# A change to a kernel

A Trainium2 kernel in raw Bass. Each change is traced through the code before it is run; then its result is given, and at the end why.

## The inputs

From the reference program:

~~~python
kernel_name = 'mk_recurrent_d1_jaxref_r8_5989d0'
_drawn_inputs = setup_inputs
def setup_inputs(seed: int=0):
    np.random.seed(seed)
    _w = jnp.asarray
    def _L0_attn_setup():
        import jax, jax.numpy as jnp
        import numpy as np
        import math
        B, S, DM = (1, 256, 512)
        H, HKV, HD = (32, 8, 128)
        EPS = 1e-06
        NEG_INF = -1e+30
        def _alibi_slopes(n_heads: int) -> np.ndarray:
            start = 2 ** (-2 ** (-(math.log2(n_heads) - 3)))
            return np.array([start * start ** i for i in range(n_heads)], dtype=np.float32)
        def _rmsnorm(t, w):
            tf = t.astype(jnp.float32)
            inv = jax.lax.rsqrt(jnp.mean(tf * tf, axis=-1, keepdims=True) + EPS)
            return (tf * inv * w).astype(t.dtype)
        key = jax.random.key(seed)
        ks = jax.random.split(key, 5)
        std = 0.02
        return {'x': jax.random.normal(ks[0], (B, S, DM), dtype=jnp.float32), 'Wq': jax.random.normal(ks[1], (H * HD, DM), dtype=jnp.float32) * std, 'Wk': jax.random.normal(ks[2], (HKV * HD, DM), dtype=jnp.float32) * std, 'Wv': jax.random.normal(ks[3], (HKV * HD, DM), dtype=jnp.float32) * std, 'Wo': jax.random.normal(ks[4], (H * HD, DM), dtype=jnp.float32).T * (std / math.sqrt(2 * 32)), 'q_norm_w': jnp.ones((HD,), dtype=jnp.float32), 'k_norm_w': jnp.ones((HD,), dtype=jnp.float32)}
    _L0_attn_in = _L0_attn_setup()
    def _L0_ffn_setup():
        import jax, jax.numpy as jnp
        import numpy as np
        ALPHA = 32
        R = 16
        SCALING = ALPHA / R
        key = jax.random.key(seed)
        k1, k2, k3, k4 = jax.random.split(key, 4)
        B_, S, D = (4, 256, 512)
        H, r, O = (8, R, 512)
        x = jax.random.normal(k1, (B_, S, D), dtype=jnp.float32)
        A = jax.random.normal(k2, (H, r, D), dtype=jnp.float32) * 0.02
        Bm = jax.random.normal(k3, (H, O, r), dtype=jnp.float32) * 0.02
        Wr = jax.random.normal(k4, (H, D), dtype=jnp.float32) * 0.02
        br = jnp.zeros((H,), dtype=jnp.float32)
        return {'x': x, 'A': A, 'B': Bm, 'Wr': Wr, 'br': br}
    _L0_ffn_in = _L0_ffn_setup()
    _d = {'L0_attn_x': _L0_attn_in['x'], 'L0_attn_Wq': _L0_attn_in['Wq'], 'L0_attn_Wk': _L0_attn_in['Wk'], 'L0_attn_Wv': _L0_attn_in['Wv'], 'L0_attn_Wo': _L0_attn_in['Wo'], 'L0_attn_q_norm_w': _L0_attn_in['q_norm_w'], 'L0_attn_k_norm_w': _L0_attn_in['k_norm_w'], 'L0_ffn_A': _L0_ffn_in['A'], 'L0_ffn_B': _L0_ffn_in['B'], 'L0_ffn_Wr': _L0_ffn_in['Wr'], 'L0_ffn_br': _L0_ffn_in['br']}
    _x0 = _d['L0_attn_x']
    _d['L0_attn_x'] = jax.random.normal(jax.random.fold_in(jax.random.key(seed), 1), (2, 512, 512), dtype=_x0.dtype)
    del _x0
    return _d
def setup_inputs(seed=0):
    import zlib
    import numpy as np
    out = dict(_drawn_inputs(seed))
    spreads = {'L0_attn_q_norm_w': (1.0, 0.6), 'L0_attn_k_norm_w': (1.0, 0.6), 'L0_ffn_br': (0.0, 0.8)}
    factors = {'L0_attn_Wq': 8.0,
     'L0_attn_Wk': 8.0,
     'L0_attn_Wv': 8.0,
     'L0_attn_Wo': 8.0,
     'L0_ffn_A': 8.0,
     'L0_ffn_B': 8.0,
     'L0_ffn_Wr': 8.0}
    for name, (base, spread) in spreads.items():
        noise = np.random.default_rng([zlib.crc32(name.encode()), seed]).standard_normal(out[name].shape)
        drawn = base * np.exp(spread * noise) if base else spread * noise
        out[name] = jnp.asarray(drawn.astype(out[name].dtype))
    for name, factor in factors.items():
        out[name] = (out[name] * factor).astype(out[name].dtype)
    return out
~~~

## The kernel

This version passes the check below. Parts that the changes do not touch are left out, as marked.

~~~python
from contextlib import ExitStack
import numpy as np
import concourse.bass as bass
from concourse import mybir
F32 = mybir.dt.float32
F32R = mybir.dt.float32r
ALU = mybir.AluOpType
ACT = mybir.ActivationFunctionType
AX = mybir.AxisListType
P = 128
BATCH, SEQ, DM = 2, 512, 512
HEADS, GROUPS, HD = 32, 8, 128
HPG = HEADS // GROUPS
QB = SEQ // P
BLOCKS = BATCH * QB
UNITS = GROUPS * BLOCKS
KC = DM // P
QW = HPG * HD
NORMED = HPG + 1
QK = NORMED * HD
QKV = QK + HD
# ... lines 22 to 31 left out
W_SLOT = 5
BY_POOL = 2
# ... lines 34 to 39 stand in the diff
C_DIST = C_IDENT + P
C_SLOPE = C_DIST + SEQ
C_FACTOR = C_SLOPE + HEADS
C_END = C_FACTOR + GROUPS * NORMED
# ... lines 44 to 61 left out
ONE = counter([1] * BLOCKS)
TWO = counter([2] * BLOCKS)
PER_HEAD = counter([HPG] * BLOCKS)
# ... lines 65 to 67 left out
PER_BATCH = counter(([1] + [0] * (QB - 1)) * BATCH)
WRITTEN = counter([16 * QUADS] * BLOCKS)
MOVED = counter([32] * BLOCKS)
QK_WRITTEN = counter([16 * QUADS] * BLOCKS)
QK_MOVED = counter([16] * BLOCKS)
K_AND_Q_LO = counter(([1] + [2] * (QB - 1)) * BATCH)
def keys_of(t):
    return t % QB + 1
def build(nc, x, wqkv, wo, aw, bt, br, qkw, consts, y):
    with ExitStack() as ctx:
# ... lines 78 to 84 left out
        ident = cst[:, C_IDENT:C_DIST]
# ... lines 86 to 89 left out
        xt_hi, xt_lo = (sb(f"xt_{p}", [KC, BLOCKS * P], F32R) for p in ("hi", "lo"))
        w_raw = sb("w_raw", [KC, QKV])
        w_hi, w_lo = (sb(f"w_{p}", [KC, QKV], F32R) for p in ("hi", "lo"))
        wo_raw = sb("wo_raw", [HPG, DM])
        wo_hi, wo_lo = (sb(f"wo_{p}", [HPG, DM], F32R) for p in ("hi", "lo"))
        squares = sb("squares", [NORMED, HD + 1])
# ... lines 96 to 101 stand in the diff
        squared = sb("squared", [QUADS, 2, QB * HPG // 2 * QUAD])
        turning = nc.dram_tensor("turning", (2, QUADS, P, SEQ), F32, kind="Internal").ap()
        qk_squared = sb("qk_squared", [QUADS, NORMED * QUAD])
        turning_qk = nc.dram_tensor("turning_qk", (2, QUADS, P, NORMED * QUAD), F32, kind="Internal").ap()
        qk_moved = sb("qk_moved", [QUADS, NORMED * QUAD])
        qk_moved_by_head = qk_moved[:, :, :].rearrange("p a (h n) -> p h a n", h=NORMED)
# ... lines 108 to 110 left out
        q_full = x_sb[:, QB - 1, :]
        pt_hi, pt_lo = (sb(f"pt_{p}", [QB, HPG * P], F32R) for p in ("hi", "lo"))
        bt_hi, bt_lo = pt_hi[:, QB - 1, :], pt_lo[:, QB - 1, :]
        o_hi, o_lo = (sb(f"o_{p}", [HPG, P], F32R) for p in ("hi", "lo"))
# ... lines 115 to 139 left out
        lt_lo = pt_lo[:, 2, :].rearrange("p (a s n) -> p a s n", a=2, s=2)
        bt_raw = gate[:, BLOCKS - 1, :]
# ... lines 142 to 148 stand in the diff
        mix_ps = psum("mix_ps", [512])
        mixed_by_head = mix_ps[:, :].rearrange("p (h n) -> p h n", h=HPG)
        mixed_by_quad = mix_ps[:, :].rearrange("p (a h n) -> p h a n", a=QUADS, h=HPG)
        out_ps = psum("out_ps", [512])
        k_ps = qkv_ps[:, 1, 0:HD]
# ... lines 154 to 181 left out
        xt_hi_done = sem("xt_hi_done")
        xt_lo_done = sem("xt_lo_done")
# ... lines 184 to 197 left out
        gate_done = sem("gate_done")
        w_left = sem("w_left")
        w_hi_done = sem("w_hi_done")
        w_lo_done = sem("w_lo_done")
        w_lo_by_dve = sem("w_lo_by_dve")
        w_lo_by_pool = sem("w_lo_by_pool")
        wo_hi_done = sem("wo_hi_done")
        wo_lo_by_pool = sem("wo_lo_by_pool")
        wo_lo_by_dve = sem("wo_lo_by_dve")
# ... lines 207 to 214 left out
        k_norm_ready = sem("k_norm_ready")
        q_norm_ready = sem("q_norm_ready")
        v_hi_ready = sem("v_hi_ready")
        v_lo_ready = sem("v_lo_ready")
        qk_turned = sem("qk_turned")
        qk_squared_ready = sem("qk_squared_ready")
        qk_written = sem("qk_written")
        qk_moved_ready = sem("qk_moved_ready")
        qk_hi_ready = sem("qk_hi_ready")
        k_full_ready = sem("k_full_ready")
        qk_lo_ready = sem("qk_lo_ready")
        scores_ready = sem("scores_ready")
        scores_taken = sem("scores_taken")
        biased_ready = sem("biased_ready")
        exp_ready = sem("exp_ready")
        recip_ready = sem("recip_ready")
        probs_ready = sem("probs_ready")
# ... lines 232 to 256 left out
        def here(t, left):
            return 0 <= t < BLOCKS * left
        def by_pe(t, left):
            return left == 1 and t >= BY_PE
        def by_both(t):
            return t % BLOCKS == W_SLOT - 2
# ... lines 263 to 276 stand in the diff
            n = keys_of(t) * P
            if h == 3 and has_half(t):
                return score_ps[:, 2, SEQ // 2:SEQ // 2 + n]
# ... lines 280 to 285 stand in the diff
            return moved[t % 2][:, :, :, j * P // 2:(j + 1) * P // 2]
        def by_quad(part, j):
            return part[:, j, :].rearrange("p (a s n) -> p a s n", a=QUADS, s=2)
# ... lines 289 to 295 left out
        def _(sp):
            def load_x(t):
                sp.dma_start(x_sb[:, t, :], x[t * P:(t + 1) * P, :]).then_inc(x_loaded[t], 16)
# ... lines 299 to 317 left out
            def move(g, t, u, soon=False):
                i, to = t % QB, moved[t % 2]
                n = (i + 1) * P // 2
                write_probs(g, t, 0)
                if soon:
                    sp.wait_ge(qk_lo_ready, K_AND_Q_LO(g, u, 0))
                    read_qk(g, u)
                write_probs(g, t, 1)
                if u is not None and not soon:
                    read_qk(g, u)
                for pair in range(2):
                    sp.wait_ge(probs_written[pair], WRITTEN(g, t, 16 * QUADS))
                    sp.dma_start(to[:, :, pair, 0:n],
                                 turning[t % 2, :, :, pair * n:(pair + 1) * n].rearrange("q p n -> p q n")).then_inc(probs_moved, 16)
# ... lines 332 to 337 left out
            def read_qk(g, u):
                sp.wait_ge(qk_written, QK_WRITTEN(g, u - BY_TURN, 16 * QUADS))
                sp.dma_start(qk_moved[:, :, :], turning_qk[u % 2, :, :, :].rearrange("q p n -> p q n")).then_inc(qk_moved_ready, 16)
            def next_w(g, chunks):
                sp.wait_ge(kv_ready, ONE(g, 0, 1))
                for c in chunks:
                    sp.dma_start(w_raw[:, c, :], wqkv[bass.ds(g + 1, 1), :, c * QKV:(c + 1) * QKV].rearrange("a p n -> p (a n)")).then_inc(w_loaded, 16)
            def next_wo(g, half):
                if half == 0:
                    sp.wait_ge(wo_lo_by_pool, (g + 1) * len(WO_POOL))
                else:
                    sp.wait_ge(wo_lo_by_dve, g + 1)
# ... lines 350 to 376 stand in the diff
                sp.wait_ge(y_ready, t + 1)
                sp.dma_start(y[t * P:(t + 1) * P, :], acc[:, t, :]).then_inc(stored, 16)
            sp.wait_ge(last_y_ready, 1)
            sp.dma_start(y[(BLOCKS - 2) * P:(BLOCKS - 1) * P, :], acc[:, BLOCKS - 2, :]).then_inc(stored, 16)
            for k, cols in enumerate(halves):
                sp.wait_ge(last_y_ready, k + 2)
                sp.dma_start(y[(BLOCKS - 1) * P:BLOCKS * P, cols], acc[:, BLOCKS - 1, cols]).then_inc(stored, 16)
            sp.wait_ge(stored, 16 * (BLOCKS + 1))
        @block.gpsimd
        def _(pool):
# ... lines 387 to 389 left out
            pool.wait_ge(half_set, 1)
            def inverse_std(t):
# ... lines 392 to 398 stand in the diff
                                            ALU.subtract).then_inc(w_lo_by_pool, 1)
            def split_first_w(c):
                pool.wait_ge(w_hi_done, c + 1)
                nc.gpsimd.tensor_tensor(w_lo[:, c, :], w_raw[:, c, :], w_hi[:, c, :].bitcast(F32),
                                        ALU.subtract).then_inc(w_lo_done, 1)
            def split_wo(group, heads):
                for h in heads:
                    pool.wait_ge(wo_hi_done, group * HPG + (h + 1))
                    nc.gpsimd.tensor_tensor(wo_lo[:, h, :], wo_raw[:, h, :], wo_hi[:, h, :].bitcast(F32),
                                            ALU.subtract).then_inc(wo_lo_by_pool, 1)
            def inverse_rms(g, u):
                pool.wait_ge(sums_ready, ONE(g, u, 1))
# ... lines 411 to 415 left out
            def turned_lo(g, t):
                for j in range(BY_POOL if by_both(t) else t % QB + 1):
                    pool.wait_ge(pt_hi_ready, PER_KEY_BLOCK(g, t, j + 1))
                    nc.gpsimd.tensor_tensor(by_quad(pt_lo, j), moved_block(t, j), by_quad(pt_hi, j).bitcast(F32),
                                            ALU.subtract).then_inc(pt_lo_by_pool, 1)
            def finish_y(m):
                pool.wait_ge(acc_ready, 1 + ONE(GROUPS - 1, m, 1))
                pool.wait_ge(gate_done, m + 1)
                pool.wait_ge(x_again[m // 2], 32)
                nc.gpsimd.tensor_tensor(acc[:, m, :], acc[:, m, :], gate[:, m, :], ALU.mult).then_inc(gated_ready, 1)
                pool.wait_ge(gated_ready, m + 1)
                nc.gpsimd.tensor_tensor(acc[:, m, :], acc[:, m, :], x_late[m], ALU.add).then_inc(y_ready, 1)
            def start_last_y():
                pool.wait_ge(gate_done, BLOCKS)
                pool.wait_ge(x_again[BLOCKS // 2 - 1], 32)
                for k, m in enumerate((BLOCKS - 2, BLOCKS - 1)):
                    nc.gpsimd.tensor_tensor(acc[:, m, :], acc[:, m, :], gate[:, m, :], ALU.mult).then_inc(rest_gated, 1)
# ... lines 433 to 452 stand in the diff
            split_first_w(0)
            inverse_std(1)
# ... lines 455 to 470 left out
        def _(act):
            def split_w(group, chunks):
                if 0 in chunks:
                    act.wait_ge(w_loaded, group * 16 * KC)
                for c in chunks:
                    if c < EARLY_W:
                        act.wait_ge(w_left, (group - 1) * EARLY_W + (c + 1))
                    nc.scalar.activation(w_hi[:, c, :], w_raw[:, c, :], ACT.Copy).then_inc(w_hi_done, 1)
# ... lines 479 to 486 left out
            def turned_x_hi(t):
                act.wait_ge(xt_turned, t + 1)
                nc.scalar.activation(xt_hi[:, :, t * P:(t + 1) * P],
                                     x_turn_ps[t % 2].rearrange("p (c n) -> p c n", c=KC),
                                     ACT.Copy).then_inc(xt_hi_done, 1)
# ... lines 492 to 502 left out
            def gate_tangents(blocks):
                for m in blocks:
# ... lines 505 to 512 stand in the diff
                for h in heads:
                    act.wait_ge(biased_ready, PER_HEAD(g, t, h + 1))
                    nc.scalar.activation(probs[:, h, 0:n], probs[:, h, 0:n], ACT.Exp, bias=neg_max[:, h:h + 1],
                                         scale=-1.0, accum_out=total[:, h:h + 1]).then_inc(exp_ready, 1)
            def normalize_probs(g, t, heads, to=probs):
                n = keys_of(t) * P
                act.wait_ge(recip_ready, TWO(g, t, heads[0] // 2 + 1))
                for h in heads:
                    nc.scalar.activation(to[:, h, 0:n], probs[:, h, 0:n], ACT.Copy,
                                         scale=recip[:, h:h + 1]).then_inc(probs_ready, 1)
            def mixed_hi(g, u, left):
                act.wait_ge(mix_ready, ONE(g, u, 1))
                nc.scalar.activation(o_part(o_hi, u, left), mixed(u, left), ACT.Copy).then_inc(o_hi_ready, 1)
            def last_mixed_hi(g, u, pair):
# ... lines 527 to 544 stand in the diff
                nc.scalar.activation(ks, k_turned, ACT.Copy, scale=both_w[:, :]).then_inc(qk_hi_ready, 1)
            def write_qk(g, u):
                act.wait_ge(qk_squared_ready, ONE(g, u - BY_TURN, 1))
                for q in range(QUADS):
                    act.dma_start(turning_qk[u % 2, q, :, :].rearrange("(k r) n -> r k n", k=QUADS),
                                  qk_squared[q * QUAD:(q + 1) * QUAD, :, :]).then_inc(qk_written, 16)
            def square_qk(g, u):
                act.wait_ge(q_ready, ONE(g, u, 1))
                if 0 < u <= BY_TURN:
                    act.wait_ge(qk_turned, TWO(g, u, 0))
                elif u > BY_TURN:
                    act.wait_ge(qk_squared_ready, ONE(g, u - BY_TURN, 0))
# ... lines 557 to 573 left out
            def slot(g, t, left):
                w_due = t % BLOCKS == W_SLOT and here(t + 3, left)
                wo_due = t % BLOCKS == 2 and here(t, left) and t > 2
# ... lines 577 to 583 left out
                if here(t, left):
                    exponentials(g, t, range(0, HPG))
                if w_due:
                    split_w(g + 1, range(EARLY_W + 1, KC))
                if left == 1 and t == W_SLOT:
# ... lines 589 to 630 stand in the diff
                for pair in range(2):
                    last_mixed_hi(g, last, pair)
            split_first_w(range(0, 1))
            turned_x_hi(0)
            split_first_w(range(1, KC))
# ... lines 636 to 691 left out
        def _(dve):
# ... lines 693 to 733 left out
            def turned_low_lo(p):
                dve.wait_ge(lt_hi_done, p + 1)
                nc.vector.tensor_tensor(lt_lo[:, p % 2, :, :], lt_ps[p], lt_hi[:, p % 2, :, :].bitcast(F32),
                                        ALU.subtract).then_inc(lt_lo_done, 1)
            def set_slope(g, t):
                if t > 0:
                    dve.wait_ge(biased_ready, PER_HEAD(g, t, 0))
# ... lines 741 to 743 left out
            def set_factor(g, u):
                if u > 0:
                    dve.wait_ge(inv_ready, ONE(g, u, 0))
                col = (g + u // BLOCKS) * NORMED
                nc.vector.tensor_copy(factor[:, :], cst[:, bass.ds(col + C_FACTOR, NORMED)]).then_inc(factor_set, 1)
            def bias(g, t, h, at_end=False, singly=False):
                n = keys_of(t) * P
                by_twos = t > 2 and not at_end and not singly and (h >= 2 or has_half(t))
                if not (by_twos and h % 2 == 1):
# ... lines 753 to 760 stand in the diff
                    slope[:, h:h + 1], HUGE, ALU.add, ALU.min, neg_max[:, h:h + 1]).then_inc(biased_ready, 1)
            def reciprocals(g, t, h):
                dve.wait_ge(exp_ready, PER_HEAD(g, t, h + 2))
                nc.vector.reciprocal(recip[:, h:h + 2], total[:, h:h + 2]).then_inc(recip_ready, 1)
            def square_probs(g, t, h):
                n = keys_of(t) * P
                dve.wait_ge(probs_ready, PER_HEAD(g, t, h + 2))
# ... lines 768 to 771 left out
                    if by_both(t - 2):
                        dve.wait_ge(moved_lo_by_dve, DVE_BLOCKS(g, t - 1, 0))
# ... lines 774 to 788 stand in the diff
                                               scalar=both_w[:, :],
                                               in1=k_hi[:, b, ks].bitcast(F32).rearrange("p (a n) -> p a n", a=QUADS),
                                               op0=ALU.mult, op1=ALU.subtract).then_inc(qk_lo_ready, 1)
            def mixed_lo(g, u, left):
                dve.wait_ge(o_hi_ready, ONE(g, u, 1))
                nc.vector.tensor_tensor(o_part(o_lo, u, left), mixed(u, left), o_part(o_hi, u, left).bitcast(F32),
                                        ALU.subtract).then_inc(o_lo_ready, 1)
            def last_mixed_lo(g, u, pair):
                dve.wait_ge(o_hi_ready, ONE(g, u, pair + 1))
# ... lines 798 to 804 left out
            def value_lo(g, u):
                b, ui = u // QB % BATCH, u % QB
# ... lines 807 to 815 left out
            def square_both(g, u):
                dve.wait_ge(q_norm_ready, ONE(g, u, 1))
                if u > BY_TURN:
                    dve.wait_ge(qk_written, QK_WRITTEN(g, u - BY_TURN, 0))
                nc.vector.transpose(qk_squared[:, :, :].rearrange("p k (h n) -> p h k n", h=NORMED),
                                    qk_norm.rearrange("p h (k n) -> p h k n", k=QUADS)).then_inc(qk_squared_ready, 1)
            def split_w(group, chunks):
                for c in chunks:
                    dve.wait_ge(w_hi_done, group * KC + (c + 1))
                    nc.vector.tensor_tensor(w_lo[:, c, :], w_raw[:, c, :], w_hi[:, c, :].bitcast(F32),
                                            ALU.subtract).then_inc(w_lo_by_dve, 1)
# ... lines 827 to 835 left out
            def turned_lo(t, n):
                dve.wait_ge(pt_hi_ready, PER_KEY_BLOCK(GROUPS - 1, t, n + 1))
                nc.vector.tensor_tensor(pt_lo[:, n, :], turn_bank(n), pt_hi[:, n, :].bitcast(F32),
                                        ALU.subtract).then_inc(pt_lo_by_dve, 1)
            def multiply_gate(blocks):
                for m in blocks:
                    dve.wait_ge(gate_tanh_done, m + 1)
                    nc.vector.scalar_tensor_tensor(out=gate[:, m, :], in0=gate_tanh[m], scalar=1.0,
                                                   in1=gate[:, m, :], op0=ALU.add, op1=ALU.mult).then_inc(gate_done, 1)
            def add_out(g, u):
                m = u % BLOCKS
                dve.wait_ge(out_ready, ONE(g, u, 1))
                nc.vector.tensor_tensor(acc[:, m, :], out_ps[:, :], acc[:, m, :], ALU.add).then_inc(acc_ready, 1)
            def last_y(m, k, share, cols):
                dve.wait_ge(rest_ready, m - (BLOCKS - 2) + 1)
                dve.wait_ge(out_ready, ONE(GROUPS - 1, BLOCKS - 2, k + 1))
# ... lines 852 to 854 left out
            def w_slot(g, t):
                square_sums(g, t + 2)
                value_lo(g, t + 2)
# ... lines 858 to 869 stand in the diff
                square_probs(g, t, 2)
                set_factor(g, t + 3)
            def last_w_slot(g, t):
                square_sums(g, t + 2)
                value_lo(g, t + 2)
                for h in range(HPG):
                    bias(g, t, h)
# ... lines 877 to 887 stand in the diff
            def wide(t):
                return keys_of(t) >= 3
            def slot(g, t, left):
                if t % BLOCKS == W_SLOT and left == 1:
# ... lines 892 to 926 left out
                if here(t + 1, left):
                    turned_qk_lo(g, t + 1)
                if here(t - 2, left) and not wide(t + 1):
                    mixed_lo(g, t - 2, left)
                if here(t, left):
# ... lines 932 to 962 stand in the diff
                for pair in range(2):
                    last_mixed_lo(g, last, pair)
                for k, cols in enumerate(halves):
                    last_y(last, k + 1, score_ps[:, k, 0:DM // 2], cols)
# ... lines 967 to 1036 left out
            bias(0, 1, 2)
            bias(0, 1, 3)
            reciprocals(0, 1, 0)
            scale_low(3)
            turned_qk_lo(0, 2)
# ... lines 1042 to 1050 stand in the diff
            normalize_q(0, 3)
            square_both(0, 3)
            dve.wait_ge(acc_ready, 1)
            slot(0, 2, GROUPS)
# ... lines 1055 to 1057 left out
        def _(pe):
            def three(out, a_hi, a_lo, b_hi, b_lo, start, stop):
                pe.matmul(out, a_hi, b_hi, start=start, stop=False)
                pe.matmul(out, a_hi, b_lo, start=False, stop=False)
                return pe.matmul(out, a_lo, b_hi, start=False, stop=stop)
            def project_q(g, t, c):
                m = t % BLOCKS
                rows = slice(m * P, (m + 1) * P)
                if c == 0:
                    if t == BY_TURN + 1:
# ... lines 1068 to 1092 stand in the diff
            def project_kv(g, t, c):
                m = t % BLOCKS
                rows = slice(m * P, (m + 1) * P)
                if c == 0 and t > 0:
                    pe.wait_ge(k_norm_ready, ONE(g, t - 1, 1))
                    pe.wait_ge(v_lo_ready, ONE(g, t - 1, 1))
# ... lines 1099 to 1122 left out
            def turn_x(t):
# ... lines 1124 to 1132 left out
                for c in range(KC):
                    tr = pe.transpose(x_turn_ps[t % 2][:, c * P:(c + 1) * P], x_sb[:, t, c * P:(c + 1) * P], ident)
                tr.then_inc(xt_turned, 1)
            def low_ranks(p):
# ... lines 1137 to 1141 left out
                for b in range(2):
                    rows = slice((2 * p + b) * P, (2 * p + b + 1) * P)
# ... lines 1144 to 1147 left out
            def turn_low(p):
# ... lines 1149 to 1153 left out
                for b in range(2):
                    tr = pe.transpose(lt_ps[p][:, b, :], low[:, p % 2, b, :], ident)
                tr.then_inc(low_turned, 1)
            def gate_in(t):
# ... lines 1158 to 1162 left out
                elif t == 6:
                    pe.wait_ge(gate_in_kept, 6)
                elif t == 7:
                    pe.wait_ge(gate_in_kept, 5)
# ... lines 1167 to 1185 stand in the diff
                    pe.wait_ge(biased_ready, PER_HEAD(g, t, 1))
                out = score_bank(t, h)
# ... lines 1188 to 1194 stand in the diff
                pe.wait_ge(xt_lo_done, (4, 6, BLOCKS)[u])
                for h in range(HPG):
                    tr = pe.transpose(turn_ps[:, h * P:(h + 1) * P], qk_norm[:, h, :], ident)
                tr.then_inc(qk_turned, 1)
# ... lines 1199 to 1204 stand in the diff
                    pe.wait_ge(probs_ready, PER_HEAD(GROUPS - 1, t, HPG))
                if t == BY_PE and n == 1:
                    pe.wait_ge(v_lo_ready, ONE(GROUPS - 1, BLOCKS - 1, 1))
                if t == BY_PE and n == 2:
                    pe.wait_ge(qk_lo_ready, K_AND_Q_LO(GROUPS - 1, BLOCKS, 0))
                for h in range(HPG):
                    tr = pe.transpose(turn_bank(n)[:, h * P:(h + 1) * P], source[:, h, n * P:(n + 1) * P], ident)
                tr.then_inc(probs_turned, 1)
            def mix(g, u, left):
                i, b = u % QB, u // QB % BATCH
                pe.wait_ge(v_lo_ready, ONE(g, u, 1))
                if u > 0:
                    pe.wait_ge(o_lo_ready, ONE(g, u - 1, 1))
# ... lines 1218 to 1257 left out
            def slot(g, t, left):
# ... lines 1259 to 1263 left out
                if here(t - 2, left):
                    mix(g, t - 2, left)
                if here(t + 3, left):
                    project(g, t + 3)
            def end(g):
# ... lines 1269 to 1284 stand in the diff
                    turn_probs(last, n)
                out(g, before)
# ... lines 1287 to 1373 left out
~~~

## The check

Each version is built for the chip and then run in the instruction-level simulator with its race detector on. The run must end, and the outputs must be finite and agree with the reference within bounds. A version can fail by a data race, a semaphore race, a deadlock, NaN or inf, wrong values, a read of memory that it has not written, or a refusal by the build. The simulator fills memory that was never written with NaN and refuses most reads of bytes that still belong to an earlier tile.

## Change 1, to the kernel above

~~~diff
--- before.py
+++ after.py
@@ -34,6 +34,7 @@
 WO_POOL, WO_DVE = (0, 1, 3), 2
 BY_TURN = QB - 1
 EARLY_W = 2
+W_DVE = 3
 QUAD = 32
 QUADS = P // QUAD
 C_IDENT = 0
@@ -96,6 +97,7 @@
         qk_norm = squares[:, :, 0:HD]
         k_full = sb("k_full", [P])
         q_hi, q_lo = (sb(f"q_{p}", [QW], F32R) for p in ("hi", "lo"))
+        last_q = w_hi[:, 0, 0:QW], w_lo[:, 0, 0:QW]
         k_hi, k_lo = (sb(f"k_{p}", [BATCH, SEQ], F32R) for p in ("hi", "lo"))
         v_hi, v_lo = (sb(f"v_{p}", [BATCH, QB, HD], F32R) for p in ("hi", "lo"))
         probs = sb("probs", [HPG, SEQ])
@@ -142,7 +144,8 @@
         late_probs = squared[:, :, :, :].rearrange("p k s n -> p k (s n)")
         x_late = [w_raw[:, :, :].rearrange("p c n -> p (c n)")[:, m * DM:(m + 1) * DM] for m in range(BLOCKS - 2)]
         x_late += [wo_raw[:, m, :] for m in range(2)]
-        gate_tanh = [wo_raw[:, 2 + m % 2, :] for m in range(BLOCKS)]
+        gate_tanh = [wo_raw[:, (m + 2) % 4, :] for m in range(BLOCKS - 2)]
+        gate_tanh += [part[:, :, :].rearrange("p a n -> p (a n)")[:, 0:DM] for part in (qk_squared, qk_moved)]
         qkv_ps = psum("qkv_ps", [2, 512])
         score_ps = psum("score_ps", [3, 512])
         turn_ps = psum("turn_ps", [512])
@@ -263,14 +266,14 @@
         def turn_bank(n):
             return (qkv_ps[:, 0, :], qkv_ps[:, 1, :], turn_ps[:, :], score_ps[:, 2, :])[n]
         def q_ps(u):
-            if u == 1:
-                return score_ps[:, 1, :]
             return turn_ps[:, :] if two_banks(u) and u % 2 == 0 else qkv_ps[:, 0, :]
         def two_banks(u):
             return u > BY_TURN
         def turned_ps():
             return (turn_ps[:, :].rearrange("p (h a n) -> p h a n", h=HPG, a=QUADS),
                     score_ps[:, 2, 0:P].rearrange("p (a n) -> p a n", a=QUADS))
+        def last_turned_ps():
+            return turned_ps()[0], qkv_ps[:, 0, 0:P].rearrange("p (a n) -> p a n", a=QUADS)
         def turned_qk(u):
             return turned_ps() if u < BY_TURN else (qk_moved_by_head[:, 0:HPG, :, :], qk_moved_by_head[:, HPG, :, :])
         def score_bank(t, h):
@@ -280,6 +283,10 @@
             return score_ps[:, h % (3 if t >= 2 else 2), 0:n]
         def has_half(t):
             return t >= 2 and keys_of(t) <= 2
+        def by_squares(t, left):
+            return here(t, left) and not is_last(t, left)
+        def is_last(t, left):
+            return left == 1 and t == BLOCKS - 1
         def last_turns(t):
             return sum(keys_of(u) for u in range(BY_PE, t))
         def moved_block(t, j):
@@ -350,27 +357,26 @@
                 sp.dma_start(wo_raw[:, 2 * half:2 * half + 2, :].rearrange("p c n -> p (c n)"),
                              wo[bass.ds(g + 1, 1), :, 2 * half * DM:2 * (half + 1) * DM].rearrange("a p n -> p (a n)")).then_inc(wo_loaded, 16)
             def slot(g, t, left):
+                if left == 1 and t == 3:
+                    load_x_again(range(0, 2))
                 if left > 1 and t in (3, 4):
                     next_w(g, range(2 * (t - 3), 2 * (t - 3) + 2))
                 if here(t, left):
-                    move(g, t, t + 2 if here(t + 2, left) else None, left == 1 and t in (W_SLOT - 1, W_SLOT))
+                    move(g, t, t + 2 if by_squares(t + 2, left) else None, left == 1 and t == W_SLOT - 1)
                 if left > 1 and t in (6, 7):
                     next_wo(g, t - 6)
-                if left == 1:
-                    load_x_again(range(2 * (t - 3), 2 * (t - 3) + 2))
                 if left == 1 and t == BY_PE - 1:
-                    load_x_again(range(BLOCKS - 2, BLOCKS))
+                    load_x_again(range(2, BLOCKS))
             def load_x_again(blocks):
                 if 0 in blocks:
                     sp.wait_ge(kv_ready, ONE(GROUPS - 1, 0, 1))
-                if BLOCKS - 1 in blocks:
-                    sp.wait_ge(wo_lo_by_pool, GROUPS * len(WO_POOL))
-                    sp.wait_ge(wo_lo_by_dve, GROUPS)
                 for m in blocks:
+                    if m == BLOCKS - 2:
+                        sp.wait_ge(gate_done, 4)
                     sp.dma_start(x_late[m], x[m * P:(m + 1) * P, :]).then_inc(x_again[m // 2], 16)
             sp.wait_ge(xt_turned, BLOCKS)
             move(0, 0, None)
-            move(0, 1, BY_TURN, True)
+            move(0, 1, BY_TURN)
             slot(0, 2, GROUPS)
             pipeline(sp, slot)
             for t in range(BLOCKS - 2):
@@ -392,7 +398,7 @@
                 pool.wait_ge(var_done, t + 1)
                 nc.gpsimd.tensor_tensor(rstd[:, t:t + 1], var_eps[:, t:t + 1], minus_half[:, 0:1], ALU.pow).then_inc(rstd_done, 1)
             def split_w(group, chunks=range(KC)):
-                pool.wait_ge(w_lo_by_dve, group * EARLY_W)
+                pool.wait_ge(w_lo_by_dve, group * W_DVE)
                 for c in chunks:
                     pool.wait_ge(w_hi_done, group * KC + (c + 1))
                     nc.gpsimd.tensor_tensor(w_lo[:, c, :], w_raw[:, c, :], w_hi[:, c, :].bitcast(F32),
@@ -433,20 +439,26 @@
                     pool.wait_ge(rest_gated, k + 1)
                     nc.gpsimd.tensor_tensor(x_late[m], x_late[m], acc[:, m, :], ALU.add).then_inc(rest_ready, 1)
             def slot(g, t, left):
-                if t % BLOCKS == W_SLOT:
+                if t % BLOCKS == W_SLOT and here(t + 3, left):
                     turned_lo(g, t - 2)
                 if here(t + 2, left):
                     inverse_rms(g, t + 2)
                 if t % BLOCKS == W_SLOT and here(t + 3, left):
-                    split_w(g + 1, range(EARLY_W, KC))
+                    split_w(g + 1, range(W_DVE, KC))
+                elif t % BLOCKS == W_SLOT:
+                    turned_lo(g, t - 2)
                 if t % BLOCKS == 2 and here(t, left) and t > 2:
                     split_wo(g + t // BLOCKS, WO_POOL)
+                if left == 1 and t == 4:
+                    finish_y(0)
                 if here(t - 1, left) and not by_both(t - 1):
+                    pool.wait_ge(qk_lo_ready, K_AND_Q_LO(g, t + 2, 0))
+                    if left == 1 and t == W_SLOT:
+                        finish_y(1)
                     turned_lo(g, t - 1)
             def end(g):
-                finish_y(0)
                 turned_lo(g, BY_PE - 1)
-                for m in range(1, BLOCKS - 2):
+                for m in range(2, BLOCKS - 2):
                     finish_y(m)
                 start_last_y()
             inverse_std(0)
@@ -505,8 +517,12 @@
                     if m == 0:
                         act.wait_ge(wo_lo_by_pool, GROUPS * len(WO_POOL))
                         act.wait_ge(wo_lo_by_dve, GROUPS)
-                    elif m >= 2:
-                        act.wait_ge(gate_done, m - 1)
+                    elif m in (4, 5):
+                        act.wait_ge(gate_done, m - 3)
+                    elif m == 6:
+                        act.wait_ge(qk_written, QK_WRITTEN(GROUPS - 1, BLOCKS - 1 - BY_TURN, 0))
+                    elif m == 7:
+                        act.wait_ge(qk_lo_ready, K_AND_Q_LO(GROUPS - 1, BLOCKS - 1, 0))
                     nc.scalar.activation(gate_tanh[m], gate[:, m, :], ACT.Tanh).then_inc(gate_tanh_done, 1)
             def exponentials(g, t, heads):
                 n = keys_of(t) * P
@@ -527,18 +543,23 @@
                 act.wait_ge(mix_ready, ONE(g, u, pair + 1))
                 nc.scalar.activation(o_hi[:, 2 * pair:2 * pair + 2, :], last_mix_ps[pair].rearrange("p (h n) -> p h n", h=2),
                                      ACT.Copy).then_inc(o_hi_ready, 1)
-            def turned_qk_hi(g, u):
+            def turned_qk_hi(g, u, is_last=False):
                 b, ui = u // QB % BATCH, u % QB
-                q_turned, k_turned = turned_qk(u)
+                q_turned, k_turned = last_turned_ps() if is_last else turned_qk(u)
                 ks = k_hi[:, b, ui * P:(ui + 1) * P].rearrange("p (a n) -> p a n", a=QUADS)
                 if u < BY_TURN:
                     act.wait_ge(qk_turned, TWO(g, u, 1))
+                elif is_last:
+                    act.wait_ge(qk_turned, 2 * BY_TURN + 1)
                 else:
                     act.wait_ge(qk_moved_ready, QK_MOVED(g, u - BY_TURN, 16))
-                nc.scalar.activation((q_hi[:, :] if ui > 0 else q_full).rearrange("p (h a n) -> p h a n", h=HPG, a=QUADS),
+                hi = last_q[0] if is_last else q_hi[:, :]
+                nc.scalar.activation((hi if ui > 0 else q_full).rearrange("p (h a n) -> p h a n", h=HPG, a=QUADS),
                                      q_turned, ACT.Copy).then_inc(qk_hi_ready, 1)
                 if u < BY_TURN:
                     act.wait_ge(qk_turned, TWO(g, u, 2))
+                elif is_last:
+                    act.wait_ge(qk_turned, 2 * BY_TURN + 2)
                 if ui == 0:
                     nc.scalar.activation(k_full[:, :].rearrange("p (a n) -> p a n", a=QUADS), k_turned, ACT.Copy,
                                          scale=both_w[:, :]).then_inc(k_full_ready, 1)
@@ -589,42 +610,43 @@
                     turned_qk_hi(g, t + 1)
                 if here(t, left):
                     normalize_probs(g, t, range(0, 2))
-                if left == 1 and t == W_SLOT:
-                    mixed_hi(g, t - 2, left)
-                if left == 1 and t < W_SLOT:
-                    gate_tangents(range(2 * (t - 3), 2 * (t - 3) + 2))
+                if left == 1 and t == 3:
+                    gate_tangents(range(0, 2))
+                if left == 1 and t == 4:
+                    gate_tangents(range(2, 6))
                 if here(t + 1, left) and not (left == 1 and t == W_SLOT):
                     turned_qk_hi(g, t + 1)
                 if here(t, left):
                     normalize_probs(g, t, range(2, HPG))
-                if here(t + 2, left):
+                if wo_due:
                     write_qk(g, t + 2)
-                if wo_due:
                     act.wait_ge(out_ready, ONE(g, t - 2, 0))
                     split_wo(g + t // BLOCKS, range(0, HPG))
-                if here(t - 2, left) and not (left == 1 and t == W_SLOT):
+                if here(t - 2, left):
                     mixed_hi(g, t - 2, left)
+                if by_squares(t + 2, left) and not wo_due:
+                    write_qk(g, t + 2)
                 if here(t - 1, left) and not by_both(t - 1):
                     moved_hi(g, t - 1)
             def end(g):
                 before, last = BLOCKS - 2, BLOCKS - 1
-                exponentials(g, before, range(0, HPG))
-                turned_qk_hi(g, last)
+                turned_qk_hi(g, last, True)
+                exponentials(g, before, range(0, 3))
                 for pair in range(2):
                     act.wait_ge(probs_written[pair], WRITTEN(g, before, 0))
                 normalize_probs(g, before, range(0, 2), late_probs)
                 mixed_hi(g, before - 2, 1)
+                exponentials(g, before, range(3, HPG))
                 normalize_probs(g, before, range(2, HPG), late_probs)
                 moved_hi(g, before - 1)
-                gate_tangents(range(4, 6))
-                exponentials(g, last, range(0, 3))
+                gate_tangents(range(6, BLOCKS))
+                exponentials(g, last, range(0, 2))
                 mixed_hi(g, before - 1, 1)
                 for n in range(keys_of(before)):
                     turned_hi(before, n)
-                exponentials(g, last, range(3, HPG))
+                exponentials(g, last, range(2, HPG))
                 normalize_probs(g, last, range(0, 2))
                 normalize_probs(g, last, range(2, HPG))
-                gate_tangents(range(6, BLOCKS))
                 mixed_hi(g, before, 1)
                 for n in range(keys_of(last)):
                     turned_hi(last, n)
@@ -753,8 +775,8 @@
                     dve.wait_ge(scores_ready, PER_HEAD(g, t, h + (2 if by_twos else 1)))
                     if t > 0 and h % 2 == 0 and not at_end:
                         dve.wait_ge(probs_squared, TWO(g, t - 1, h // 2 + 1))
-                    if at_end and h == 0:
-                        dve.wait_ge(probs_ready, PER_HEAD(g, t, 0))
+                    if at_end:
+                        dve.wait_ge(probs_ready, PER_HEAD(g, t - 1, h + 1))
                     dve.sem_inc(scores_taken, 1)
                 nc.vector.tensor_tensor_reduce(
                     probs[:, h, 0:n], score_bank(t, h), cst[:, C_DIST + SEQ - n:C_DIST + SEQ],
@@ -774,15 +796,16 @@
                 blocks = squared[:, :, h // 2, :].rearrange("p k (j h n) -> p h j k n", j=QB, h=HPG // 2)
                 nc.vector.transpose(blocks[:, :, 0:keys_of(t), :, :],
                                     probs[:, h:h + 2, 0:n].rearrange("p h (j k n) -> p h j k n", k=QUADS, n=QUAD)).then_inc(probs_squared, 1)
-            def turned_qk_lo(g, u):
+            def turned_qk_lo(g, u, is_last=False):
                 b, ui = u // QB % BATCH, u % QB
                 ks = slice(ui * P, (ui + 1) * P)
-                q_turned, k_turned = turned_qk(u)
+                q_turned, k_turned = last_turned_ps() if is_last else turned_qk(u)
                 if ui > 0:
                     dve.wait_ge(qk_hi_ready, TWO(g, u, 1))
                     by_quad_of_head = "p (h a n) -> p h a n"
-                    nc.vector.tensor_tensor(q_lo[:, :].rearrange(by_quad_of_head, h=HPG, a=QUADS), q_turned,
-                                            q_hi[:, :].bitcast(F32).rearrange(by_quad_of_head, h=HPG, a=QUADS),
+                    hi, lo = last_q if is_last else (q_hi[:, :], q_lo[:, :])
+                    nc.vector.tensor_tensor(lo.rearrange(by_quad_of_head, h=HPG, a=QUADS), q_turned,
+                                            hi.bitcast(F32).rearrange(by_quad_of_head, h=HPG, a=QUADS),
                                             ALU.subtract).then_inc(qk_lo_ready, 1)
                 dve.wait_ge(qk_hi_ready, TWO(g, u, 2))
                 nc.vector.scalar_tensor_tensor(out=k_lo[:, b, ks].rearrange("p (a n) -> p a n", a=QUADS), in0=k_turned,
@@ -858,12 +881,13 @@
                 for h in range(HPG):
                     bias(g, t, h)
                 moved_lo(g, t - 2)
-                split_w(g + 1, range(0, EARLY_W))
+                split_w(g + 1, range(0, W_DVE - 1))
                 normalize_k(g, t + 2)
+                reciprocals(g, t, 0)
+                reciprocals(g, t, 2)
+                split_w(g + 1, range(W_DVE - 1, W_DVE))
                 normalize_q(g, t + 2)
-                reciprocals(g, t, 0)
                 square_both(g, t + 2)
-                reciprocals(g, t, 2)
                 add_out(g, t - 3)
                 square_probs(g, t, 0)
                 turned_qk_lo(g, t + 1)
@@ -877,11 +901,10 @@
                 moved_lo(g, t - 2)
                 reciprocals(g, t, 0)
                 reciprocals(g, t, 2)
-                add_out(g, t - 3)
                 turned_qk_lo(g, t + 1)
                 normalize_k(g, t + 2)
                 normalize_q(g, t + 2)
-                square_both(g, t + 2)
+                add_out(g, t - 3)
                 square_probs(g, t, 0)
                 mixed_lo(g, t - 2, 1)
                 square_probs(g, t, 2)
@@ -932,31 +955,30 @@
                     square_probs(g, t, 2)
                 if t % BLOCKS == 2 and here(t, left) and t > 2:
                     split_wo(g + t // BLOCKS)
-                if left == 1 and t == 4:
-                    multiply_gate(range(2, 4))
             def end(g):
                 before, last = BLOCKS - 2, BLOCKS - 1
                 for h in range(3):
                     bias(g, before, h, singly=True)
+                turned_qk_lo(g, last, True)
                 reciprocals(g, before, 0)
                 add_out(g, before - 3)
                 bias(g, before, 3, singly=True)
+                multiply_gate(range(2, 4))
+                mixed_lo(g, before - 2, 1)
                 reciprocals(g, before, 2)
-                turned_qk_lo(g, last)
-                mixed_lo(g, before - 2, 1)
                 for h in range(3):
                     bias(g, last, h, at_end=True)
+                add_out(g, before - 2)
+                bias(g, last, 3, at_end=True)
                 multiply_gate(range(4, 6))
-                add_out(g, before - 2)
                 mixed_lo(g, before - 1, 1)
-                bias(g, last, 3, at_end=True)
+                reciprocals(g, last, 0)
                 for n in range(keys_of(before)):
                     turned_lo(before, n)
-                reciprocals(g, last, 0)
                 reciprocals(g, last, 2)
                 add_out(g, before - 1)
+                multiply_gate(range(6, BLOCKS))
                 mixed_lo(g, before, 1)
-                multiply_gate(range(6, BLOCKS))
                 for n in range(keys_of(last)):
                     turned_lo(last, n)
                 last_y(before, 0, out_ps[:, :], slice(0, DM))
@@ -1042,9 +1064,9 @@
             reciprocals(0, 1, 2)
             turned_low_lo(2)
             split_wo(0)
-            turned_low_lo(3)
             square_sums(0, 3)
             value_lo(0, 3)
+            turned_low_lo(3)
             square_probs(0, 1, 0)
             square_probs(0, 1, 2)
             normalize_k(0, 3)
@@ -1068,25 +1090,16 @@
                         pe.wait_ge(qk_lo_ready, K_AND_Q_LO(g, BY_TURN, 0))
                     elif two_banks(t):
                         pe.wait_ge(q_norm_ready, ONE(g, t - 2, 1))
-                    elif t > 1:
+                    elif t > 0:
                         pe.wait_ge(q_norm_ready, ONE(g, t - 1, 1))
-                    if t == 1:
+                    if t < 2:
                         pe.wait_ge(xt_lo_done, t + 1)
-                if t == 0 and c == 0:
-                    pe.wait_ge(w_hi_done, 1)
-                    pe.wait_ge(xt_hi_done, 1)
-                    pe.matmul(q_ps(t), xt_hi[:, c, rows], w_hi[:, c, 0:QW], start=True, stop=False)
-                    pe.wait_ge(w_lo_done, 1)
-                    pe.matmul(q_ps(t), xt_hi[:, c, rows], w_lo[:, c, 0:QW], start=False, stop=False)
-                    pe.wait_ge(xt_lo_done, 1)
-                    pe.matmul(q_ps(t), xt_lo[:, c, rows], w_hi[:, c, 0:QW], start=False, stop=False)
-                    return
                 if t == 0:
                     pe.wait_ge(w_lo_done, c + 1)
-                elif m == 0 and c < EARLY_W:
-                    pe.wait_ge(w_lo_by_dve, (g + t // BLOCKS - 1) * EARLY_W + (c + 1))
+                elif m == 0 and c < W_DVE:
+                    pe.wait_ge(w_lo_by_dve, (g + t // BLOCKS - 1) * W_DVE + (c + 1))
                 elif m == 0:
-                    pe.wait_ge(w_lo_by_pool, (g + t // BLOCKS - 1) * (KC - EARLY_W) + (c - EARLY_W + 1))
+                    pe.wait_ge(w_lo_by_pool, (g + t // BLOCKS - 1) * (KC - W_DVE) + (c - W_DVE + 1))
                 last = three(q_ps(t), xt_hi[:, c, rows], xt_lo[:, c, rows], w_hi[:, c, 0:QW], w_lo[:, c, 0:QW], c == 0, c == KC - 1)
                 if c == KC - 1:
                     last.then_inc(q_ready, 1)
@@ -1167,19 +1180,17 @@
                 a = t // 2 % 2
                 three(gate_ps[t][:, :], lt_hi[:, a, t % 2, :], lt_lo[:, a, t % 2, :], bt_hi, bt_lo,
                       True, True).then_inc(gate_in_done, 1)
-            def scores(g, t, h):
+            def scores(g, t, h, q=(q_hi[:, :], q_lo[:, :])):
                 n, hs, b = keys_of(t) * P, slice(h * HD, (h + 1) * HD), t // QB % BATCH
-                if h == 0:
+                if h == 0 and (t % QB > 0 or t == 0):
                     pe.wait_ge(qk_lo_ready, K_AND_Q_LO(g, t + 1, 0))
-                    if t % QB == 0:
-                        pe.wait_ge(k_full_ready, PER_BATCH(g, t, 1))
+                if h == 0 and t % QB == 0:
+                    pe.wait_ge(k_full_ready, PER_BATCH(g, t, 1))
                 if t < 2:
                     if t > 0 or h >= 2:
                         pe.wait_ge(biased_ready, PER_HEAD(g, t, h - 1))
                     if h == 0:
                         pe.wait_ge(lt_lo_done, t + 1)
-                    if t == 0 and h == 1:
-                        pe.wait_ge(q_norm_ready, 2)
                 elif h == 0:
                     pe.wait_ge(biased_ready, PER_HEAD(g, t, 0))
                 elif h == 3 and not has_half(t):
@@ -1188,7 +1199,7 @@
                 if t % QB == 0:
                     last = pe.matmul(out, q_full[:, hs], k_full[:, :], start=True, stop=True)
                 else:
-                    last = three(out, q_hi[:, hs], q_lo[:, hs], k_hi[:, b, 0:n], k_lo[:, b, 0:n], True, True)
+                    last = three(out, q[0][:, hs], q[1][:, hs], k_hi[:, b, 0:n], k_lo[:, b, 0:n], True, True)
                 last.then_inc(scores_ready, 1)
             def turn_q(g, u):
                 pe.wait_ge(q_norm_ready, ONE(g, u, 1))
@@ -1199,6 +1210,13 @@
             def turn_k(g, u):
                 pe.wait_ge(k_norm_ready, ONE(g, u, 1))
                 pe.transpose(score_ps[:, 2, 0:P], qk_norm[:, HPG, :], ident).then_inc(qk_turned, 1)
+            def turn_last_qk(g, u):
+                pe.wait_ge(q_norm_ready, ONE(g, u, 1))
+                pe.wait_ge(k_norm_ready, ONE(g, u, 1))
+                for h in range(HPG):
+                    tr = pe.transpose(turn_ps[:, h * P:(h + 1) * P], qk_norm[:, h, :], ident)
+                tr.then_inc(qk_turned, 1)
+                pe.transpose(qkv_ps[:, 0, 0:P], qk_norm[:, HPG, :], ident).then_inc(qk_turned, 1)
             def turn_probs(t, n):
                 source = probs if t == BLOCKS - 1 else late_probs
                 if n == 0:
@@ -1269,16 +1287,17 @@
                 before, last = BLOCKS - 2, BLOCKS - 1
                 for h in range(3):
                     scores(g, before, h)
+                turn_last_qk(g, last)
                 out(g, before - 3)
                 scores(g, before, 3)
                 mix(g, before - 2, 1)
                 for h in range(3):
-                    scores(g, last, h)
+                    scores(g, last, h, last_q)
                 out(g, before - 2)
+                scores(g, last, 3, last_q)
                 mix(g, before - 1, 1)
                 for n in range(keys_of(before)):
                     turn_probs(before, n)
-                scores(g, last, 3)
                 out(g, before - 1)
                 mix(g, before, 1)
                 for n in range(keys_of(last)):
~~~

### Trace

**Step 1. Hunks in order.**
- `W_DVE = 3`: new split of the `w_lo` chunks between DVE and Pool.
- `last_q`: an alias of chunk 0, columns 0:512, of `w_hi`/`w_lo`.
- `gate_tanh`: `wo_raw` rows 2,3,0,1,2,3, then `qk_squared` and `qk_moved`.
- `q_ps(1)` moves to `qkv_ps` bank 0; `last_turned_ps` uses `turn_ps` and `qkv_ps` bank 0.
- `by_squares`, `is_last`: new predicates.
- SP: `load_x_again` timing and waits, `soon` only at t=4, no `read_qk` for block 7.
- Pool: `W_DVE`, order at slot 5, an extra `qk_lo_ready` wait, early `finish_y(0)`, `finish_y(1)`.
- ACT: tangent waits, the last `turned_qk_hi`, a later `write_qk`, a new `end`.
- DVE: per-head `probs_ready` wait, the last `turned_qk_lo`, slot orders, `end`, prologue order.
- PE: first projection, `W_DVE` waits, `scores` waits and operands, `turn_last_qk`, `end`.

**Step 2. W_DVE counts.** DVE splits `range(0, 2)` and `range(2, 3)`, three increments of `w_lo_by_dve` per group. For group 1 Pool waits for 3, then splits chunk 3 only, giving `w_lo_by_pool` = 1. PE for t=8, g=0 waits for DVE 1, 2, 3 and then Pool `0*1 + (3-3+1)` = 1. For g=6 the values are 19, 20, 21 and 7. They agree.

Can DVE overwrite `w_lo` chunk 2 while PE reads it? DVE waits for `w_hi_done` at `group*KC + 3`, so it follows ACT's overwrite of `w_hi` chunk 2. The same projection matmuls read both halves. ACT's placement of chunk 2 is left out, but this hunk leaves it alone. DVE now does both reciprocals first; they wait for four exponentials, which ACT issues before its chunk 3 split. No cycle appears.

**Step 3. last_q.** Does a projection still read `w_hi[:, 0, :]`? Block 7 is projected in slot 4 (`t + 3`). `turn_last_qk` comes later on PE, whose matmuls complete in program order. ACT writes only after `qk_turned >= 7`, and DVE writes `w_lo` after `qk_hi_ready`. Group 7 has no next weights. `scores(7, h, last_q)` waits for `K_AND_Q_LO(g, 8, 0)`, which includes both increments of block 7. Shapes are [128, 512] F32R, split as (4, 4, 32); the bytes are written before they are read.

**Step 4. qk_turned count.** Blocks 0, 1, 2 give 6 increments, and no later block turns this way because loop slots start at 3. The last turn gives 7 and 8, matching `2 * BY_TURN + 1` and `+ 2`.

**Step 5. Banks of the last turn.** `turn_ps` last held q of block 6 and `qkv_ps` bank 0 holds q of block 7. `q_norm_ready` for 7 covers both DVE reads, and the normalisation depends on ACT's squares. ACT may read k in `qkv_ps` 0 while DVE reads q in `turn_ps`: different banks. DVE reads k only after `TWO(g, 7, 2)`. Later `turn_probs(6, 0)` reuses `qkv_ps` 0, but PE has by then waited for all of block 7's lo parts in `scores(7, 0)`.

**Step 6. gate_tanh buffers.** Tangents 0..3 use rows 2, 3, 0, 1, free after the two `wo_lo` waits at m=0. Tangents 4 and 5 reuse rows 2 and 3 and wait for `gate_done` 1 and 2. Tangent 6 uses `qk_squared` (640 elements, 512 needed). Its wait `QK_WRITTEN(7, 4, 0)` covers indices 0..3, blocks 3..6, and block 7 is never squared. Tangent 7 uses `qk_moved` after `K_AND_Q_LO(7, 7, 0)`, so block 6's last reader is done.

**Step 7. x_late[6], x_late[7].** These DMAs land in `wo_raw` rows 0 and 1, which tangents 2 and 3 used. Could removal of the `wo_lo` waits expose them? `gate_done >= 4` follows DVE's reads of both, and tangent 0 had already waited for the `wo_lo` counts. SP blocks here after `move(5)`; DVE's `multiply_gate(range(2, 4))` needs nothing further from SP.

**Step 8. qk_moved reuse.** `move(4, 6, soon)` waits for `K_AND_Q_LO(g, 6, 0)`, so block 5's readers are finished. The first `read_qk(0, 3)` follows both probability writes and has no earlier reader. In the printed weight slot, `square_probs(g, t, 2)` comes after `turned_qk_lo(g, t + 1)`.

**Step 9. write_qk moved.** ACT now does `mixed_hi(t-2)` first. `mix(t-2)` needs probabilities moved earlier, not `read_qk(t+2)`, so SP's wait does not close a cycle. At t=10 `wo_due` implies left≥2, so block 12 exists. Block 4 in slot 2 is written by the second branch.

**Step 10. Pool's new wait.** At t=2 it needs 1+2+2+2 = 7, DVE's `turned_qk_lo(0, 3)`. At t=5, left 1, it needs block 6, which `last_w_slot` issues. ACT's `moved_hi(t-1)` already follows `turned_qk_hi(t+1)`, so Pool was held nearly as late before. Slot 5 with left=1 takes the `elif` and still turns block 3 once. `finish_y(1)` needs block 1's sum from slot 4 and `gate_done` 2. The first `multiply_gate` is not printed; old tangents 2 and 3 waited on those same counts in slot 4, so it comes early enough.

**Step 11. scores without the lo wait.** For t=4, 8 only `q_full` and `k_full` are read. ACT issues `q_full` first, then the copy that raises `k_full_ready`. The Trainium skill calls ACT strict FIFO but does not plainly state completion order between two ACTIVATEs; this is a residual risk. `k_lo` is guarded again by `scores(5)`.

**Step 12. End schedules.** DVE's `bias(7, h)` waits for `PER_HEAD(g, 6, h + 1)`: each head's normalised read is over before `probs[:, h]` and `neg_max` are replaced. For h=3 ACT reaches count 4 after `reciprocals(6, 2)`, which precedes it on DVE. `mixed_lo(4)` needs `mixed_hi(4)`, which precedes `exponentials(6, 3)`. PE's `scores(7, 3)` needs only bias 0 of block 7. `turned_lo(6, n)` follows `reciprocals(7, 0)`, whose two exponentials ACT issues before `turned_hi(6, n)`. The four queues advance.

**Step 13. Prologue.** `q_ps(1)` in `qkv_ps` 0 waits for `q_norm_ready` 1 through `t > 0`, and the removed wait in `scores(0, 0, 1)` guarded only the old bank as far as printed lines show. Is there a cycle? `project_kv(1)` already waited for k's normalisation of block 0. PE's prologue is left out, as are the banks of `x_turn_ps`, `lt_ps` and the wait around `turned_low_lo(3)`. The merged first projection waits for `w_lo_done` and `xt_lo_done`, which follow their hi parts.

**Step 14. Weighing.** No printed line yields a fault. The riskiest new access is the last q in `w_hi`/`w_lo` and `qkv_ps` 0; `qk_turned` 7/8 and `K_AND_Q_LO(g, 8, 0)` close it. What remains is the unseen prologue, where a deadlock or bank race could hide, and step 11. The forecast is a pass.

Verdict before the run: it passes the check (chance of passing: 77 in 100).

### Result

The version passed the check. It also gave the right result on a Trainium2 chip.

## Why change 1 passed

A near version failed with a data race:

~~~text
RaceCondition: Single-core race (core 0)
READ(q_hi) without proper synchronization with prior op WRITE(q_hi) which is Activation instruction #1382, but this READ is only synchronized with Activation instructions through #1380.
Prior Instruction I-1515 : ACT Activation wait:S[qk_turned]>=7 out=[dt.float32r@q_hi_set:[[512, 128], [1, 512]]] in=[dt.float32@turn_ps_set:[[512, 128], [1, 512]], 0, 1, 0] func=ActivationFunctionType.Copy  update:S[qk_hi_ready]++1
[cut]
~~~

From that version to this one:

~~~diff
--- before.py
+++ after.py
@@ -98,4 +98,5 @@
         k_full = sb("k_full", [P])
         q_hi, q_lo = (sb(f"q_{p}", [QW], F32R) for p in ("hi", "lo"))
+        last_q = w_hi[:, 0, 0:QW], w_lo[:, 0, 0:QW]
         k_hi, k_lo = (sb(f"k_{p}", [BATCH, SEQ], F32R) for p in ("hi", "lo"))
         v_hi, v_lo = (sb(f"v_{p}", [BATCH, QB, HD], F32R) for p in ("hi", "lo"))
@@ -553,5 +554,6 @@
                 else:
                     act.wait_ge(qk_moved_ready, QK_MOVED(g, u - BY_TURN, 16))
-                nc.scalar.activation((q_hi[:, :] if ui > 0 else q_full).rearrange("p (h a n) -> p h a n", h=HPG, a=QUADS),
+                hi = last_q[0] if is_last else q_hi[:, :]
+                nc.scalar.activation((hi if ui > 0 else q_full).rearrange("p (h a n) -> p h a n", h=HPG, a=QUADS),
                                      q_turned, ACT.Copy).then_inc(qk_hi_ready, 1)
                 if u < BY_TURN:
@@ -802,6 +804,7 @@
                     dve.wait_ge(qk_hi_ready, TWO(g, u, 1))
                     by_quad_of_head = "p (h a n) -> p h a n"
-                    nc.vector.tensor_tensor(q_lo[:, :].rearrange(by_quad_of_head, h=HPG, a=QUADS), q_turned,
-                                            q_hi[:, :].bitcast(F32).rearrange(by_quad_of_head, h=HPG, a=QUADS),
+                    hi, lo = last_q if is_last else (q_hi[:, :], q_lo[:, :])
+                    nc.vector.tensor_tensor(lo.rearrange(by_quad_of_head, h=HPG, a=QUADS), q_turned,
+                                            hi.bitcast(F32).rearrange(by_quad_of_head, h=HPG, a=QUADS),
                                             ALU.subtract).then_inc(qk_lo_ready, 1)
                 dve.wait_ge(qk_hi_ready, TWO(g, u, 2))
@@ -1178,5 +1181,5 @@
                 three(gate_ps[t][:, :], lt_hi[:, a, t % 2, :], lt_lo[:, a, t % 2, :], bt_hi, bt_lo,
                       True, True).then_inc(gate_in_done, 1)
-            def scores(g, t, h):
+            def scores(g, t, h, q=(q_hi[:, :], q_lo[:, :])):
                 n, hs, b = keys_of(t) * P, slice(h * HD, (h + 1) * HD), t // QB % BATCH
                 if h == 0 and (t % QB > 0 or t == 0):
@@ -1197,5 +1200,5 @@
                     last = pe.matmul(out, q_full[:, hs], k_full[:, :], start=True, stop=True)
                 else:
-                    last = three(out, q_hi[:, hs], q_lo[:, hs], k_hi[:, b, 0:n], k_lo[:, b, 0:n], True, True)
+                    last = three(out, q[0][:, hs], q[1][:, hs], k_hi[:, b, 0:n], k_lo[:, b, 0:n], True, True)
                 last.then_inc(scores_ready, 1)
             def turn_q(g, u):
@@ -1290,7 +1293,7 @@
                 mix(g, before - 2, 1)
                 for h in range(3):
-                    scores(g, last, h)
+                    scores(g, last, h, last_q)
                 out(g, before - 2)
-                scores(g, last, 3)
+                scores(g, last, 3, last_q)
                 mix(g, before - 1, 1)
                 for n in range(keys_of(before)):
~~~

The delicate place is the end of the last group. PE now issues `turn_last_qk(g, last)` after three heads of block 6, and `scores(g, before, 3)` follows it. ACT's `turned_qk_hi(g, last, True)` waits only for `qk_turned` 7, so nothing makes it wait for head 3's matmuls, which still read block 6's q from `q_hi` and `q_lo`. The kernel holds because `last_q = w_hi[:, 0, 0:QW], w_lo[:, 0, 0:QW]` gives block 7 its own bytes. Block 7's projection was the last reader of those bytes, and it precedes `turn_last_qk` on PE.

The near version wrote block 7's q into `q_hi`. Its message names that ACT write, I-1515 with `S[qk_turned]>=7`, and a READ of `q_hi` synchronized only through Activation #1380, while the write is #1382. The reader's own line is cut, but by elimination it is a matmul of `scores(g, before, 3)`: DVE's subtraction waits for this write through `qk_hi_ready`, and `scores(g, last, h)` follows a wait for `qk_lo_ready`. DVE's write of `q_lo` had the same exposure (not run separately).

Before change 1, `exponentials(g, before, range(0, HPG))` preceded `turned_qk_hi(g, last)` on ACT. Each exponential needs its bias, which needs its scores, so all four heads had been read.

The deciding rule comes from the code and the message: a buffer may be refilled by another engine only after a wait that covers its last reader.

The trace in hindsight. The forecast was right. Step 3 decided it: it showed that the projections are done with `w_hi` and `w_lo` chunk 0, and that block 7's q is written before it is read. It did not say why a second buffer was needed. Step 12 followed the end schedules for progress but never noted that `scores(6, 3)` reads the old q after the turn, which is the near version's fault. Recounted, `qk_turned` 7 and 8, `w_lo_by_dve` 19 to 21 and the Pool wait's 7 all hold. Step 13, the chunk 2 part of step 2 and the first `multiply_gate` in step 10 rested on left-out lines; the simulator pass settles those doubts for the simulator. Step 11's completion-order doubt is settled there too, while the chip run shows only one right result.

To carry over. When a refill of an operand buffer is moved earlier in a pipeline's tail, list every read of the old contents still issued after the refill's trigger, and check that the refill waits for them or goes to other bytes. Then check the last reader of those other bytes.
